# A change to a kernel

A Trainium2 kernel in raw Bass. Each change is traced through the code before it is run; then its result is given, and at the end why.

## The inputs

From the reference program:

~~~python
kernel_name = 'mk_seq_preln_d2_jaxref_r8_c55f4f'
~~~

The reference program's inputs, by name, type and shape:

~~~text
L0_attn_x: float32 [4, 1024, 128]
L0_attn_Wq: float32 [128, 128]
L0_attn_bq: float32 [128]
L0_attn_Wk: float32 [128, 128]
L0_attn_bk: float32 [128]
L0_attn_Wv: float32 [128, 128]
L0_attn_bv: float32 [128]
L0_attn_Wo: float32 [128, 128]
L0_attn_bo: float32 [128]
L0_ffn_W1: float32 [8, 128, 512]
L0_ffn_b1: float32 [8, 512]
L0_ffn_W2: float32 [8, 512, 128]
L0_ffn_b2: float32 [8, 128]
L0_ffn_Wr: float32 [128, 8]
L0_ffn_br: float32 [8]
L0_ffn_gamma: float32 [128]
L0_ffn_beta: float32 [128]
L1_attn_W_qkv: float32 [384, 128]
L1_attn_b_qkv: float32 [384]
L1_attn_W_out: float32 [128, 128]
L1_attn_b_out: float32 [128]
L1_ffn_gate_w: float32 [8, 128]
L1_ffn_w_gate: float32 [8, 128, 176]
L1_ffn_w_up: float32 [8, 128, 176]
L1_ffn_w_down: float32 [8, 176, 128]
L1_ffn_sw_gate: float32 [128, 352]
L1_ffn_sw_up: float32 [128, 352]
L1_ffn_sw_down: float32 [352, 128]
~~~

## The kernel

This version passes the check below. Parts that the changes do not touch are left out, as marked.

~~~python
from contextlib import ExitStack
import numpy as np
import concourse.bass as bass
from concourse import mybir
ALU = mybir.AluOpType
ACT = mybir.ActivationFunctionType
AX = mybir.AxisListType.X
F32 = mybir.dt.float32
BF16 = mybir.dt.bfloat16
I32 = mybir.dt.int32
U32 = mybir.dt.uint32
P = 128
B, SEQ, D = 4, 1024, 128
# ... lines 14 to 16 left out
IB = SEQ // P
CT = 4
CW = CT * P
# ... lines 20 to 105 left out
def setup(nc, k, inp, ln0):
    freed = []
    with ExitStack() as ctx:
# ... lines 109 to 138 left out
        def _(sp):
            for b in range(B):
                sp.dma_start(k.x[:, b * IB:(b + 1) * IB, :], xv[:, b * IB:(b + 1) * IB, :]).then_inc(x_in[b], 16)
# ... lines 142 to 180 left out
        def _(dve):
# ... lines 182 to 188 left out
            for b in range(B):
                dve.wait_ge(x_in[b], 16)
                for t in range(b * IB, (b + 1) * IB):
# ... lines 192 to 439 left out
                        mm = pe.matmul(v_ps[c % VB][:, t, :], rows(t), k.wv[layer][:, :], start=True, stop=True)
                    mm.then_inc(v_done, 1)
                if lead:
                    pe.wait_ge(cov_v, COV_V * b + 2)
                    pe.wait_ge(qcq_s, b * CB + 1)
                    pe.matmul(work_ps[:, D:D + 1], k.wk[1][:, :], mean_x[:, :], start=True, stop=True)
                    pe.matmul(work_ps[:, 0:D], gram_x[:, :], k.wk[1][:, :], start=True, stop=True).then_inc(cov_p, 1)
                    pe.wait_ge(cov_v, COV_V * b + 5)
                    pe.matmul(gramw_ps[:, :], k.wk[1][:, :], gram_w[:, :], start=True, stop=True).then_inc(cov_p, 1)
                    pe.wait_ge(cov_v, COV_V * b + 6)
                    pe.transpose(work_ps[0:H, 0:D], mean_bd[:, 0, :], k.ident[:, :]).then_inc(cov_p, 1)
                    pe.wait_ge(cov_v, COV_V * b + 8)
                    pe.matmul(work_ps[:, 0:D], mean_bdT[:, :], mean_bdT[:, :], start=True, stop=True).then_inc(cov_p, 1)
                    pe.wait_ge(cov_v, COV_V * b + 9)
                    for c in range(CB):
                        n = b * CB + c
                        pe.wait_ge(qcq_s, n + 1)
                        pe.wait_ge(q_s, CB + n + 1)
                        pe.matmul(work_ps[:, :], cov[:, :], qf[c][:, :], start=True, stop=True).then_inc(y_s, 1)
                        pe.wait_ge(est_v, 2 * n + 1)
                        pe.wait_ge(qcq_s, n + 2)
                        for t in range(CT):
                            pe.matmul(est_ps[:, t, 0:H], qcq[:, t * P:(t + 1) * P], k.head_of[:, :], start=True, stop=True)
                            mm = pe.matmul(est_ps[:, t, H:2 * H], qf[c][:, t * P:(t + 1) * P], mean_bd[:, 1, :], start=True, stop=True)
                        mm.then_inc(est_s, 1)
        @block.sync
        def _(sp):
            for c in range(CB):
                sp.nop().then_inc(stored[c], 1)
            def store(b):
                for c in range(CB):
                    n = b * CB + c
                    cols = slice(c * CW, (c + 1) * CW)
                    done = SPLITS * CB + SPLITS * n + SPLITS
                    sp.wait_ge(v_s, VB + n + 1)
                    sp.dma_start(k.v_rows[layer][bass.ds(n * CW, CW), :].rearrange("(t p) d -> p t d", p=P), vst[c][:, :, :]).then_inc(stored[c], 16)
                    sp.wait_ge(qsplit, done)
                    for s in range(SPLIT):
                        sp.dma_start(k.q_parts[s, bass.ds(b * D, D), cols], qp[c][:, s, :]).then_inc(stored[c], 16)
                    sp.wait_ge(ksplit, done)
                    for s in range(SPLIT):
                        sp.dma_start(k.k_parts[s, bass.ds(b * D, D), cols], kp[c][:, s, :]).then_inc(stored[c], 16)
            if layer == 0:
                def fill(x):
                    for rows, odd in ((slice(64, P), 0), (slice(0, 64), 1)):
                        cols = slice((2 * x + odd) * 2 * SEQ, (2 * x + odd + 1) * 2 * SEQ)
                        for dst, const in ((k.qs, k.fill[0]), (k.ks, k.fill[1])):
                            sp.dma_start(dst[rows, cols], const[rows, :]).then_inc(blank_s[x], 16)
                fill(0)
                store(0)
                fill(1)
                store(1)
                fill(2)
                store(2)
                fill(3)
                store(3)
                sp.wait_ge(blank_s[1], 64)
                load_pass0(sp, k, 1)
                sp.wait_ge(blank_s[2], 64)
                sp.wait_ge(blank_s[3], 64)
            else:
                with sp.Fori(0, B) as b:
                    store(b)
            for c in range(CB):
                sp.wait_ge(stored[c], free(B))
def load_pass0(queue, k, x):
    at_x = slice(x * G0 * HD, (x + 1) * G0 * HD)
    first = (x % 4) * (G0 * SEQ)
    pair_of = lambda part, e: part.rearrange("(e d a) t -> e d (a t)", e=2, a=2)[e:e + 1]
    pairs_of = lambda part, e: part.rearrange("y (e d a) t -> y e d (a t)", e=2, a=2)[:, e]
    arrived = k.kq_in[x % 2]
    for e in range(2):
        cols = slice(first + e * 2 * SEQ, first + (e + 1) * 2 * SEQ)
        for u, n in ((0, 3), (1, 3), (2, 2)):
            at = 64 * e + u * SPLIT * HD
            queue.dma_start(k.qs[at:at + n * HD, cols], pair_of(k.q_parts[u, at_x, :], e).broadcast_to([n, HD, 2 * SEQ])).then_inc(arrived, 16)
            queue.dma_start(k.ks[at:at + n * HD, cols], pairs_of(k.k_parts[0:n, at_x, :], e)).then_inc(arrived, 16)
        at = 64 * (1 - e)
        queue.dma_start(k.qs[at:at + HD, cols], pair_of(k.q_parts[2, at_x, :], e)).then_inc(arrived, 16)
        queue.dma_start(k.ks[at:at + HD, cols], pair_of(k.k_parts[2, at_x, :], e)).then_inc(arrived, 16)
# ... lines 520 to 531 stand in the diff
            return ctx.enter_context(nc.semaphore(f"a0_{name}"))
        def sb(name, shape, dt=F32):
            return ctx.enter_context(nc.sbuf_tensor(f"a0_{name}", shape, dt))
        qs, ks = k.qs, k.ks
        vst = sb("vst", [P, 2, IB, G * HD])
        vx = sb("vx", [P, IB, G * 32])
        mx, top = sb("mx", [P, 2, G * IB]), sb("top", [P, G * IB])
        parts, left = sb("parts", [G * IB, SPLIT, P], BF16), sb("left", [G * IB, P])
        den16, rec16 = sb("den16", [P, 2, 16]), sb("rec16", [P, 2, 16])
        eT = sb("eT", [P, 4, G, CW])
        num, rden = sb("num", [P, 2, CW]), sb("rden", [P, 2, CW])
        S = [ctx.enter_context(nc.psum_tensor(f"a0_S{i}", [P, CW], F32)) for i in range(4)]
        ST = [ctx.enter_context(nc.psum_tensor(f"a0_ST{i}", [P, CW], F32)) for i in range(2)]
        O = [ctx.enter_context(nc.psum_tensor(f"a0_O{i}", [P, CW], F32)) for i in range(2)]
        ones_s, v_in, max_in, packed_s = (sem(x) for x in ("ones", "v_in", "max_in", "packed"))
        kq_in = k.kq_in
        score_s, max_s, turn_s, part_s = sem("score"), sem("max"), sem("turn"), sem("part")
        sturn_s, e_done, pv, oc, ctx_s, vx_s = (sem(x) for x in ("sturn", "exp", "pv", "o_copied", "ctx", "vx"))
        den_in, rec_s, rden_in = sem("den_in"), sem("rec"), sem("rden_in")
        block = ctx.enter_context(nc.Block())
        def run(slot, lead=None):
            for p in range(-AHEAD, 0):
                slot(None, p)
            for p in range(NB_):
                slot(0, p)
            with lead.Fori(1, ITERS - 2) as it:
                for p in range(NB_):
                    slot(it, p)
            for it in (ITERS - 2, ITERS - 1):
                for p in range(NB_):
# ... lines 562 to 572 stand in the diff
        def topped(it, p, at):
            if it is None:
                return 0 if p == at - NA else None
            if p != at or (isinstance(it, int) and it + 1 >= ITERS):
                return None
# ... lines 578 to 584 stand in the diff
        DMAS_Q, DMAS_MAX, DMAS_REC = LOADS0, 2 * SPLIT, G + 1
        col = lambda j: (j % 2 * 2 + j // 2) * SEQ
        PARTS = 5
        @block.sync
        def _(sp):
            def load_v(x):
                sp.dma_start(vst[:, bass.ds(x % 2, 1), :, :].rearrange("p o i c -> p (o i) c"),
                             k.v_rows[0][bass.ds((x // 4) * SEQ, SEQ), bass.ds((x % 4) * (G * HD), G * HD)].rearrange("(i p) c -> p i c", p=P)).then_inc(v_in, 16)
            def store_max(x):
                sp.wait_ge(part_s, PARTS * x + PARTS)
                for s in range(SPLIT):
                    for e in range(2):
                        at = (HD if e else STACK) + s
                        sp.dma_start(qs[at:at + 1, half(x) + e * 2 * SEQ:half(x) + (e + 1) * 2 * SEQ].rearrange("o (c q) -> o c q", q=P),
                                     parts[16 * e:16 * e + 16, s, :]).then_inc(max_in, 16)
            def step(it):
                if it + 3 < ITERS:
                    sp.wait_ge(score_s, NA * it + (AHEAD + 2))
                    load_pass0(sp, k, it + 3)
                if it + 1 < ITERS:
                    sp.wait_ge(vx_s, 2 * it + 1)
                    load_v(it + 1)
                    store_max(it + 1)
            load_v(0)
            sp.wait_ge(kq_in[0], 16 * DMAS_Q)
            load_pass0(sp, k, 2)
            store_max(0)
            for it in range(ITERS):
                step(it)
            sp.wait_ge(max_in, 16 * DMAS_MAX * ITERS)
            sp.wait_ge(v_in, 16 * ITERS)
        @block.tensor
        def _(pe):
            def turn(x):
                pe.wait_ge(part_s, PARTS * x + 1)
                pe.transpose(S[0][0:G * IB, 3 * P:4 * P], top[:, :], k.ident[:, :]).then_inc(turn_s, 1)
            def slot(it, p):
                x, r, na = max_piece(it, p)
                if x is None and topped(it, p, TURNAT) is not None:
                    turn(topped(it, p, TURNAT))
                if x is not None and p % 2 == 0:
                    i, j0, lo, hi = A[r]
                    if r == 0:
                        pe.wait_ge(kq_in[x % 2], 16 * DMAS_Q * (x // 2 + 1))
                    if not (it is None and na < 4):
                        pe.wait_ge(max_s, na - 2)
                    if topped(it, p, TURNAT) is not None:
                        turn(topped(it, p, TURNAT))
                    diag = hi == (i + 1) * P
                    for j in (j0, j0 + 1):
                        rows = slice(64 * (j % 2), 64 * (j % 2) + 64)
                        mm = pe.matmul(S[j][:, 0:hi - lo], qs[rows, half(x) + col(j) + i * P:half(x) + col(j) + (i + 1) * P],
                                       ks[rows, half(x) + col(j) + lo:half(x) + col(j) + hi], start=True, stop=not diag)
                        if not diag:
                            mm.then_inc(score_s, 1)
                    if diag:
                        for j in (j0, j0 + 1):
                            pe.matmul(S[j][:, hi - lo - P:hi - lo], k.ident_b[:, :], k.causal_b[:, :],
                                      start=False, stop=True).then_inc(score_s, 1)
                if live(it):
                    hf, kb, lo, hi = GROUPS[p // G]
                    j = p % G
                    if p == 0:
                        pe.wait_ge(max_in, 16 * DMAS_MAX * (it + 1))
                    if not (isinstance(it, int) and it == 0 and p < 2):
                        pe.wait_ge(e_done, it * NB_ + (p - 1))
                    diag = lo == kb * P
                    mm = pe.matmul(ST[p % 2][:, 0:hi - lo], ks[:, half(it) + col(j) + kb * P:half(it) + col(j) + (kb + 1) * P],
                                   qs[:, half(it) + col(j) + lo:half(it) + col(j) + hi], start=True, stop=not diag)
                    if diag:
                        mm = pe.matmul(ST[p % 2][:, 0:P], k.causal_b[:, :], k.ident_b[:, :], start=False, stop=True)
                    mm.then_inc(sturn_s, 1)
                xv = it if p >= PV_LAG else before(it)
                if live(xv) and (p - PV_LAG) % G == 0:
                    gi = ((p - PV_LAG) % NB_) // G
                    hf, kb, lo, hi = GROUPS[gi]
                    pe.wait_ge(e_done, xv * NB_ + (G * gi + G))
                    if gi == 0:
                        pe.wait_ge(vx_s, 2 * xv + 1)
                    if hf == 1 and kb == IB // 2:
                        pe.wait_ge(vx_s, 2 * xv + 2)
                    if gi in (0, FIRST_HALF) and not (isinstance(xv, int) and xv == 0):
                        pe.wait_ge(oc, 2 * xv - (1 if gi == 0 else 0))
                    for j in range(G):
                        mm = pe.matmul(O[hf][32 * j:32 * j + 32, lo - hf * CW:hi - hf * CW], vx[:, kb, 32 * j:32 * j + 32],
                                       eT[:, gi % 4, j, 0:hi - lo], start=(kb == 0), stop=(kb == (hf + 1) * IB // 2 - 1))
                    mm.then_inc(pv, 1)
            for it, ps in [(None, range(-AHEAD, 0))] + [(it, range(NB_)) for it in range(ITERS)] + [(ITERS, range(NB_ // 2))]:
                for p in ps:
                    slot(it, p)
        @block.scalar
        def _(act):
            def slot(it, p):
                if live(it):
                    hf, kb, lo, hi = GROUPS[p // G]
                    gi = p // G
                    act.wait_ge(sturn_s, it * NB_ + (p + 1))
                    if p % G == 0 and not (isinstance(it, int) and it == 0 and gi < 4):
                        act.wait_ge(pv, it * NG + (gi - 3))
                    act.activation(eT[:, gi % 4, p % G, 0:hi - lo], ST[p % 2][:, 0:hi - lo], ACT.Exp, scale=SCALE0).then_inc(e_done, 1)
            for p in range(NB_):
                slot(0, p)
            with act.Fori(1, ITERS) as it:
                for p in range(NB_):
                    slot(it, p)
        @block.gpsimd
        def _(pool):
            vxv = vx[:, :, :].rearrange("p i (j c) -> p i j c", c=32)
            def copy_v(x, part):
                src = vst[:, bass.ds(x % 2, 1), part * IB // 2:(part + 1) * IB // 2, :].rearrange("p o i c -> p (o i) c")
                pool.tensor_copy(vxv[:, part * IB // 2:(part + 1) * IB // 2, :, 0:HD],
                                 src.rearrange("p i (j d) -> p i j d", d=HD)).then_inc(vx_s, 1)
            def normalize(x, hf):
                if hf == 0 and not (isinstance(x, int) and x < 4):
                    pool.wait_ge(packed_s, 16 * G * (x - 3))
                pool.wait_ge(rden_in, 16 * DMAS_REC * (2 * x + hf + 1))
                pool.tensor_tensor(ctxT[:, bass.ds(x % 4, 1), hf * CW:(hf + 1) * CW].rearrange("p o t -> p (o t)"),
                                   num[:, hf, :], rden[:, hf, :], ALU.mult).then_inc(ctx_s, 1)
            def gather(x, hf):
                pool.wait_ge(oc, 2 * x + hf + 1)
                pool.dma_start(den16[:, hf, :], num[HD::32, hf, :].rearrange("j (b c) -> j b c", c=16)).then_inc(den_in, 16)
            def spread(x, hf):
                pool.wait_ge(rec_s, 2 * x + hf + 1)
                pool.wait_ge(ctx_s, 2 * x + hf + 1)
                pool.dma_start(k.den_rows[hf].rearrange("j (b c) -> (j b) c", c=16), rec16[:, hf, :]).then_inc(rden_in, 16)
                pool.wait_ge(rden_in, 16 * (DMAS_REC * (2 * x + hf) + 1))
                for j in range(G):
                    pool.dma_start(rden[32 * j:32 * j + HD, hf, :], k.den_rows[hf, j:j + 1, :].broadcast_to([HD, CW])).then_inc(rden_in, 16)
            def pack(x):
                pool.wait_ge(ctx_s, 2 * x + 3)
                if x > 0:
                    pool.wait_ge(packed_s, 16 * G * x)
                for j in range(G):
                    h = (x % 4) * G + j
                    pool.dma_start(packed[h * HD:(h + 1) * HD, (x // 4) * SEQ:(x // 4 + 1) * SEQ],
                                 ctxT[32 * j:32 * j + HD, x % 4, :]).then_inc(packed_s, 16)
            def step(it):
                if it > 0:
                    pool.wait_ge(pv, NG * it)
                    copy_v(it, 1)
                    gather(it - 1, 1)
                    spread(it - 1, 1)
                gather(it, 0)
                if it > 0:
                    normalize(it - 1, 1)
                    pack(it - 1)
                if it + 1 < ITERS:
                    pool.wait_ge(v_in, 16 * it + 32)
                    pool.wait_ge(pv, NG * it + 8)
                    copy_v(it + 1, 0)
                spread(it, 0)
                normalize(it, 0)
            pool.memset(vx[:, :, :], 0.0).then_inc(ones_s, 1)
            pool.memset(rden[:, :, :], 1.0).then_inc(ctx_s, 1)
            pool.wait_ge(ones_s, 1)
            pool.memset(vxv[:, :, :, HD:HD + 1], 1.0).then_inc(ones_s, 1)
            pool.wait_ge(ones_s, 2)
            pool.wait_ge(v_in, 16)
            copy_v(0, 0)
            copy_v(0, 1)
            for it in range(ITERS):
                step(it)
            gather(ITERS - 1, 1)
            spread(ITERS - 1, 1)
            normalize(ITERS - 1, 1)
            pack(ITERS - 1)
            pool.wait_ge(packed_s, 16 * G * ITERS)
        @block.vector
        def _(dve):
            dve.memset(mx[:, 1, :], GONE)
            dve.drain()
            def slot(it, p):
                x = topped(it, p, TOPAT)
                if x is not None:
                    dve.wait_ge(max_s, NA * x + NA)
                    if not (isinstance(x, int) and x == 0):
                        dve.wait_ge(turn_s, x)
                    dve.tensor_tensor(top[:, :], mx[:, 0, :], mx[:, 1, :], ALU.max).then_inc(part_s, 1)
                turned = S[0][0:G * IB, 3 * P:4 * P]
                x = topped(it, p, TURNAT + 1)
                if x is not None:
                    dve.wait_ge(part_s, PARTS * x + 2)
                    dve.scalar_tensor_tensor(left[:, :], turned, -1.0, parts[:, 0, :], ALU.mult, ALU.subtract).then_inc(part_s, 1)
                x, r, na = max_piece(it, p)
                if x is not None:
                    i, j, lo, hi = A[r]
                    dve.wait_ge(score_s, na + 1)
                    if r == 0 and not (it is None and x == 0):
                        dve.wait_ge(part_s, PARTS * x - (PARTS - 1))
                    dve.tensor_reduce(mx[:, lo // CW, col(j) // P + i:col(j) // P + i + 1], S[j][:, 0:hi - lo], AX, ALU.max).then_inc(max_s, 1)
                x = topped(it, p, TURNAT)
                if x is not None:
                    dve.wait_ge(turn_s, x + 1)
# ... lines 778 to 788 stand in the diff
                for at, hf, y in ((COPY1, 1, before(it)), (COPY0, 0, it)):
                    if p == at and live(y):
                        dve.wait_ge(pv, NG * y + (FIRST_HALF if hf == 0 else NG))
                        if not (isinstance(y, int) and y == 0):
                            dve.wait_ge(ctx_s, 2 * y + hf)
                        dve.tensor_copy(num[:, hf, :], O[hf][:, :]).then_inc(oc, 1)
                for at, hf, y in ((RDEN1, 1, before(it)), (RDEN0, 0, it)):
                    if p == at and live(y):
                        dve.wait_ge(den_in, 16 * (2 * y + hf + 1))
                        if not (isinstance(y, int) and y == 0):
                            dve.wait_ge(rden_in, 16 * DMAS_REC * (2 * y + hf - 1))
                        dve.reciprocal(rec16[:, hf, :], den16[:, hf, :]).then_inc(rec_s, 1)
            run(slot, dve)
def out_project(nc, k, layer, ctx_all):
    with ExitStack() as ctx:
        def sem(name):
            return ctx.enter_context(nc.semaphore(f"o{layer}_{name}"))
        def sb(name, shape, dt=F32):
            return [ctx.enter_context(nc.sbuf_tensor(f"o{layer}_{name}{c}", shape, dt)) for c in range(CB)]
        def ps(name, shape):
            return [ctx.enter_context(nc.psum_tensor(f"o{layer}_{name}{c}", shape, F32)) for c in range(CB)]
        c_in, cT = sb("c_in", [P, CT, D]), sb("cT", [D, CW])
        cT_ps, y_ps = ps("cT_ps", [D, CW]), ps("y_ps", [P, CT, D])
        c_s, turned, cT_s, y_s, x_s, bias_s = (sem(x) for x in ("c", "turned", "cT", "y", "x", "bias"))
        block = ctx.enter_context(nc.Block())
        @block.gpsimd
        def _(pool):
            with pool.Fori(0, B) as b:
                for c in range(CB):
                    n = b * CB + c
                    pool.wait_ge(turned, n + 1)
                    quads = ctx_all[:, :, :].rearrange("p t d -> p (t d)").rearrange("p (b g i e) -> p b i g e", b=B, g=H // 4, i=IB)
                    pool.tensor_copy(c_in[c][:, :, :].rearrange("p t (g e) -> p t g e", g=H // 4),
                                     quads[:, bass.ds(b, 1), c * CT:(c + 1) * CT].rearrange("p o i g e -> p (o i) g e")).then_inc(c_s, 1)
                    x = k.x[:, bass.ds(n * CT, CT), :]
                    pool.tensor_tensor(x, x, k.bo_all[layer][:, :].rearrange("p (o d) -> p o d", o=1).broadcast_to([P, CT, D]), ALU.add).then_inc(bias_s, 1)
        @block.tensor
        def _(pe):
            for c in range(CB):
                pe.nop().then_inc(turned, 1)
                pe.nop().then_inc(y_s, 1)
            with pe.Fori(0, B) as b:
                for c in range(CB):
                    n = b * CB + c
                    pe.wait_ge(c_s, n + 1)
                    pe.wait_ge(cT_s, n + 1)
                    for t in range(CT):
                        mm = pe.transpose(cT_ps[c][:, t * P:(t + 1) * P], c_in[c][:, t, :], k.ident[:, :])
                    mm.then_inc(turned, 1)
                for c in range(CB):
                    n = b * CB + c
                    pe.wait_ge(cT_s, CB + n + 1)
                    pe.wait_ge(x_s, n + 1)
                    for t in range(CT):
                        mm = pe.matmul(y_ps[c][:, t, :], cT[c][:, t * P:(t + 1) * P], k.wo[layer][:, :], start=True, stop=True)
                    mm.then_inc(y_s, 1)
        @block.scalar
        def _(act):
            for c in range(CB):
                act.nop().then_inc(cT_s, 1)
            with act.Fori(0, B) as b:
                for c in range(CB):
                    n = b * CB + c
                    act.wait_ge(turned, CB + n + 1)
                    act.wait_ge(y_s, n + 1)
                    act.activation(cT[c][:, :], cT_ps[c][:, :], ACT.Copy).then_inc(cT_s, 1)
        @block.vector
        def _(dve):
            for c in range(CB):
                dve.nop().then_inc(x_s, 1)
            with dve.Fori(0, B) as b:
                for c in range(CB):
                    n = b * CB + c
                    dve.wait_ge(bias_s, n + 1)
                    dve.wait_ge(y_s, CB + n + 1)
                    at = bass.ds(n * CT, CT)
                    dve.tensor_tensor(k.x[:, at, :], y_ps[c][:, :, :], k.x[:, at, :], ALU.add).then_inc(x_s, 1)
def attention1(nc, k, search, ctx_all):
    UN, QU, GU = 64, 16, 8
    ITERS, TOTAL = NT * H // UN, NT * H
    QUADS, GROUPS = TOTAL // 4, TOTAL // 8
    PAIRS, PAIR = B * H // 4, 4 * IB
# ... lines 871 to 876 left out
    with ExitStack() as ctx:
# ... lines 878 to 883 left out
        v = sb("v", [P, 2, IB, 4 * (HD + 1)])
# ... lines 885 to 916 left out
        S = [ctx.enter_context(nc.psum_tensor(f"a1_S{i}", [P, SEQ], F32)) for i in range(2)]
# ... lines 918 to 937 left out
        PV_PARTS = ((0, 3), (3, 6), (6, IB))
# ... lines 939 to 947 left out
        def _(sp):
# ... lines 949 to 960 left out
            def store_max(q):
# ... lines 962 to 964 left out
                m, i = q // IB, q % IB
                rows = qs[STACK:ROWS, m % 2 * 4 * SEQ:(m % 2 + 1) * 4 * SEQ].rearrange("s (h i g r) -> s h i g r", h=4, i=IB, g=4)
# ... lines 967 to 971 left out
            sp.dma_start(ks[STACK:ROWS, :].rearrange("s (h t) -> s h t", t=P),
                         ones_b[:, :].rearrange("s (o t) -> s o t", o=1).broadcast_to([SPLIT, 8 * IB, P])).then_inc(ones_in, 16)
# ... lines 974 to 977 left out
            for m in range(PAIRS):
                for i in range(IB):
                    store_max(m * IB + i)
# ... lines 981 to 984 left out
                    if i == 4 and 0 < m < PAIRS - 1:
                        sp.wait_ge(pv, IB * m + 1)
# ... lines 987 to 990 left out
        def _(pe):
# ... lines 992 to 994 left out
            def slot(it, h):
                n = lagged(it, h, 0, UN, TOTAL)
                if n is not None:
# ... lines 998 to 1001 left out
                    for lo in range(0, SEQ, CW):
                        mm = pe.matmul(S[h % 2][:, lo:lo + CW], qs[0:STACK, tile(h):tile(h) + P], ks[0:STACK, base(h) + lo:base(h) + lo + CW],
                                       start=True, stop=True)
                    mm.then_inc(s_done, 1)
                for piece, (kb0, kb1) in enumerate(PV_PARTS):
# ... lines 1007 to 1016 left out
                    for kb in range(kb0, kb1):
                        for j in range(4):
                            mm = pe.matmul(O[32 * j:32 * j + HD + 1, :], v[:, h0 // PAIR, kb, j * (HD + 1):(j + 1) * (HD + 1)],
                                           eT[:, h0 % RING + j, kb * P:(kb + 1) * P], start=(kb == 0), stop=(kb == IB - 1))
                    if kb1 == IB:
# ... lines 1022 to 1031 left out
                if lagged(it, h, OTL, UN, TOTAL) is not None and ends(h, OTL):
# ... lines 1033 to 1036 left out
                    pe.wait_ge(checked, min(latest, GROUPS) if isinstance(it, int) else latest)
                    pe.transpose(OT[:, 0:P], oT[((h - OTL) // 4) % 2][:, :], k.ident[:, :]).then_inc(ot, 1)
                if lagged(it, h, TURN, UN, TOTAL) is not None:
# ... lines 1040 to 1047 left out
                    for kb in range(IB):
                        block_of = slice(kb * P, (kb + 1) * P)
                        pe.matmul(ST[:, block_of], ks[:, base(hl) + kb * P:base(hl) + (kb + 1) * P], qs[:, tile(hl):tile(hl) + P], start=True, stop=False)
# ... lines 1051 to 1359 left out
def experts0(nc, k, inp, packed, ln1):
    UPS, MS = FC0 * CB, 2 * B
    with ExitStack() as ctx:
# ... lines 1363 to 1400 left out
        with nc.Block() as block:
# ... lines 1402 to 1476 left out
            def _(act):
                def deviation(b):
                    act.wait_ge(var_s, b + 1)
                    act.activation(std[:, b * IB:(b + 1) * IB], var[:, b * IB:(b + 1) * IB], ACT.Sqrt).then_inc(std_s, 1)
# ... lines 1481 to 1494 left out
            def _(dve):
# ... lines 1496 to 1505 left out
                def add_stats(n):
# ... lines 1507 to 1515 left out
                    if n % CB == CB - 1:
                        of_batch = slice(n // CB * IB, (n // CB + 1) * IB)
                        dve.drain()
                        dve.tensor_scalar(var[:, of_batch], mv[:, of_batch, 1], LN_EPS, None, ALU.add).then_inc(var_s, 1)
                def norm_add(n):
                    tiles = slice(n * CT, (n + 1) * CT)
                    if n % CB == 0:
                        of_batch = slice(n // CB * IB, (n // CB + 1) * IB)
# ... lines 1524 to 1707 left out
def experts1(nc, k, inp, out):
# ... lines 1709 to 1716 left out
    with ExitStack() as ctx:
# ... lines 1718 to 1738 left out
        G_ps, U_ps, W_ps, Y_ps = ps("G", [P, CW]), ps("U", [P, CW]), ps("W", [P, CW]), ps("Y", [P, CW])
# ... lines 1740 to 2000 left out
~~~

## The check

Each version is built for the chip and then run in the instruction-level simulator with its race detector on. The run must end, and the outputs must be finite and agree with the reference within bounds. A version can fail by a data race, a semaphore race, a deadlock, NaN or inf, wrong values, a read of memory that it has not written, or a refusal by the build. The simulator fills memory that was never written with NaN and refuses most reads of bytes that still belong to an earlier tile.

## Change 1, to the kernel above

~~~diff
--- before.py
+++ after.py
@@ -520,12 +520,19 @@
 def attention0(nc, k, ctxT, packed):
     G = 4
     ITERS = B * (H // G)
-    A = [(i, j, lo, min(lo + CW, (i + 1) * P)) for i in range(IB) for lo in range(0, (i + 1) * P, CW) for j in range(G)]
+    LEAD = 4
     GROUPS = [(hf, kb, max(hf * CW, kb * P), (hf + 1) * CW) for hf in range(2) for kb in range((hf + 1) * IB // 2)]
+    strips = [(i, lo, min(lo + CW, (i + 1) * P)) for i in range(IB) for lo in range(0, (i + 1) * P, CW)]
+    A = []
+    for g in range(len(GROUPS)):
+        hf, kb, lo, hi = GROUPS[(g - LEAD) % len(GROUPS)]
+        strip = next(s for s in strips if s[2] - s[1] == hi - lo)
+        strips.remove(strip)
+        A += [(strip[0], j, strip[1], strip[2]) for j in range(G)]
     NA, NG = len(A), len(GROUPS)
     NB_ = G * NG
     FIRST_HALF = (IB // 2)
-    AHEAD = NA + NA // 2
+    AHEAD = NA + G * LEAD
     assert NA == NB_
     with ExitStack() as ctx:
         def sem(name):
@@ -562,11 +569,12 @@
                     slot(it, p)
             for p in range(NB_ // 2):
                 slot(ITERS, p)
+        SPLIT_AT = NA - G * LEAD
         def max_piece(it, p):
             if it is None:
                 n = AHEAD + p
                 return n // NA, n % NA, n
-            x, r = (it + 1, p + NA // 2) if p < NA // 2 else (it + 2, p - NA // 2)
+            x, r = (it + 1, p + G * LEAD) if p < SPLIT_AT else (it + 2, p - SPLIT_AT)
             return (None, None, None) if isinstance(it, int) and x >= ITERS else (x, r, it * NB_ + (AHEAD + p))
         def live(it):
             return it is not None and not (isinstance(it, int) and it >= ITERS)
@@ -578,7 +586,7 @@
             return it + 1
         before = lambda it: None if it is None or (isinstance(it, int) and it == 0) else it - 1
         half = lambda x: (x % 4) * (G * SEQ)
-        TOPAT, TURNAT = NA // 2, NA // 2 + 4
+        TOPAT, TURNAT = SPLIT_AT, SPLIT_AT + 4
         PV_LAG = G + 2
         COPY0, RDEN0 = G * FIRST_HALF + 4, G * FIRST_HALF + 14
         COPY1, RDEN1 = 4, 14
@@ -778,11 +786,11 @@
                     if not (isinstance(x, int) and x == 0):
                         dve.wait_ge(max_in, 16 * DMAS_MAX * x)
                     dve.tensor_scalar(parts[:, 0, :], turned, -1.0, None, ALU.mult).then_inc(part_s, 1)
-                x = topped(it, p, TURNAT + 2)
+                x = topped(it, p, TURNAT + 1)
                 if x is not None:
                     dve.wait_ge(part_s, PARTS * x + 3)
                     dve.tensor_copy(parts[:, 1, :], left[:, :]).then_inc(part_s, 1)
-                x = topped(it, p, TURNAT + 3)
+                x = topped(it, p, TURNAT + 2)
                 if x is not None:
                     dve.wait_ge(part_s, PARTS * x + 4)
                     dve.tensor_tensor(parts[:, 2, :], left[:, :], parts[:, 1, :], ALU.subtract).then_inc(part_s, 1)
~~~

### Trace

1. The hunks, in order.
- Hunk 1: `LEAD = 4`; `A` is rebuilt from `strips`, matched by width to `GROUPS[(g - LEAD) % 12]`; `AHEAD` goes from 72 to `NA + 16 = 64`. Touches the order of writes to `S[0..3]`, columns of `mx`, `score_s`, `max_s`, and the wait in sync `step`.
- Hunk 2: `SPLIT_AT = 48 - 16 = 32`; `max_piece` switches pass at p = 32 instead of 24. Touches `kq_in`, `part_s`.
- Hunk 3: `TOPAT, TURNAT` go from 24, 28 to 32, 36. Touches `top`, `S[0]` columns 384:512, `turn_s`.
- Hunk 4: the writes of `parts[:, 1]` and `parts[:, 2]` move to p = 37 and 38. Touches `part_s`, `left`, `parts`.

2. Building `A`. With IB = 8, CW = 512, `GROUPS` widths are 512, 384, 256, 128 (hf 0), then 512 ×4 (kb 0..3), 512, 384, 256, 128 (kb 4..7). Strips: (0,0,128), (1,0,256), (2,0,384), (3,0,512), then for i = 4..7 (i,0,512) with (4,512,640), (5,512,768), (6,512,896), (7,512,1024). Both lists hold six of 512 and two each of 384, 256, 128, so `next` always finds a strip. g = 0 takes `GROUPS[8]`, width 512. The order:
- r 0–3: (3,0,512), diagonal, width 512
- r 4–7: (2,0,384), diagonal, width 384
- r 8–11: (1,0,256); r 12–15: (0,0,128)
- r 16–35: (4,0,512), (5,0,512), (6,0,512), (7,0,512), (7,512,1024)
- r 36–47: (6,512,896), (5,512,768), (4,512,640).
All 12 strips appear once, NA = 48 = NB_, the assert holds. `mx[:, lo // CW, col(j) // P + i]` gets the same set of columns, in another order.

3. Is `na` still consistent with `x` and `r`? For p < 32: `na = 48*it + 64 + p = 48*(it+1) + (p + 16)`. For p ≥ 32: `48*it + 64 + p = 48*(it+2) + (p - 32)`. Both equal `48*x + r`. The prologue covers n = 0..63: pass 0 whole and r 0..15 of pass 1, and it = 0, p = 0 continues at r = 16. AHEAD and SPLIT_AT are even, so `p % 2 == 0` still gives even r and j0 in {0, 2}. The counts agree.

4. `topped` in the prologue: `p == at - NA`. TOPAT gives p = −16, n = 48, r = 0 of pass 1; TURNAT gives p = −12, r = 4. In steady state `top` is at p = 32 (r = 0) and the turn at p = 36 (r = 4), the same offsets as before. `dve.wait_ge(max_s, NA * x + NA)` at p = 32 waits for the reduce of r = 47 at p = 31. The r = 0 wait `part_s >= 5x - 4` for x = it + 2 is `5(it+1) + 1`, the `top` just issued. Met.

5. The turn shares `S[0]` with the scores: `pe.transpose(S[0][0:G * IB, 3 * P:4 * P], top, ...)` writes partitions 0–31, columns 384:512. Could it overwrite scores of r = 0, which now fill 0:512? At TURNAT, `pe.wait_ge(max_s, na - 2)` with na = 48x + 4 needs 48x + 2 reduces, that is r = 0 and r = 1 done. The transpose is issued after that wait, so the reduce of `S[0]` is complete. The strip at r = 4 has width 384, its diagonal matmul writes `hi - lo - P:hi - lo` = 256:384, so nothing at r = 4 lands on 384:512. The next `S[0]` write, r = 8, has width 256 and also stays clear.

6. Bank conflict on `S[0]`: do DVE's reads of `turned` overlap a PE write to that bank? PE writes `S[0]` at r = 4 (p = 36) and r = 8 (p = 40).
- First read, `tensor_scalar(parts[:, 0, :], turned, ...)`, stands at p = 36 after the reduce block, behind `dve.wait_ge(score_s, na + 1)` with na + 1 = 48x + 5. r = 4 is diagonal, so the increments sit on the causal matmuls, j = 0 first; count 48x + 5 is the last `S[0]` write of r = 4. PE then writes `S[1]`, `ST`, `O`, other banks.
- Second read, `scalar_tensor_tensor(left, turned, ...)`, stands at p = 37 before the reduce of r = 5. PE's r = 8 write waits for `max_s >= 48x + 6`, the reduce of r = 5, issued after it on DVE. The Trainium skill, page "PSUM — Partial Sum Buffer", states that the VectorE queue is strict FIFO, and this position in the slot is not altered by the diff.
The bank is held apart by those two waits.

7. Written bits: the fp32 transpose touches quadrant 0 of `S[0]`, then the r = 4 matmul with `start=True` clears the bank's bits and sets columns 0:384; the `start=False` causal matmul adds on 256:384, where they are set. By the same page, `first_mm` clears bits and keeps data, so `turned` survives.

8. Hunk 4, order of `part_s` on DVE for pass x. p = 32: `top` gives 5x + 1. p = 36: `parts[:, 0]` gives 5x + 2. p = 37: `left` waits 5x + 2, gives 5x + 3; reduce; the TURNAT block is skipped; the moved block waits `PARTS * x + 3`, copies `left`, gives 5x + 4. p = 38: waits 5x + 4, gives 5x + 5. Each read of `left` or `parts[:, 1]` follows its writer's increment; no wait needs a later instruction. Prologue: p = −12, −11, −11, −10. `store_max(x - 1)` reading `parts` is covered by `max_in >= 96x` before `parts[:, 0]`, and the chain carries it on.

9. Sync `step(it)`: `score_s >= 48*it + 66 = 48(it+1) + 18`, reached at it, p = 0, as the old 74 was. `load_pass0(it + 3)` fills the quarter `(it - 1) % 4`, whose last `ST` read is at it − 1, p = 47, earlier on PE; the Trainium skill, page "TensorE: Matmul & The Clock Gate", states that matmuls complete in program order. Semaphore side: the load raises `kq_in[(it+1) % 2]`; PE's wait on it for x = it + 1 stands at it − 1, p = 32, or n = 48 for it = 0, before score 66. Ordered. `store_max(it + 1)` needs 5(it+1) + 5, made at it, p = 38; PE's matching `max_in` wait for it + 1 comes at the next p = 0. PE's earlier `max_in` wait, at it, p = 0, precedes the turn, so a later store cannot fill it.

10. The tail, ITERS depending on H (left out). At it = ITERS − 2, p ≥ 32, x = ITERS gives None; `topped` gives ITERS − 1, so the `x is None` branch turns at p = 36. `turn` waits for `top`, which waited for all reduces, so `S[0]` is free; the previous `turned` reads were a pass earlier. `dve`'s `Fori(1, ITERS - 2)` has x ≤ ITERS − 1. At ITERS − 1 both helpers return None; the final half range has no pieces.

11. Deadlock: `COPY0` = 20, `RDEN0` = 30, `COPY1`, `RDEN1` are unchanged and wait on `pv`, `den_in`, `rden_in`, `ctx_s`. PE's turn at p = 36 needs `top` at DVE p = 32, which needs scores up to PE p = 30. Pool's `pv >= 12*it + 8` arrives from PE p = 34. No cycle forms. No new buffers, operands or engines appear.

12. Weighing. No fault was found. The riskiest new access is the transpose into `S[0]` columns 384:512 now that r = 0 is 512 wide; `pe.wait_ge(max_s, na - 2)` closes it, and the 384-wide strip at r = 4 leaves the turned values alone. The maxima are the same set in another order. The forecast is a pass.

Verdict before the run: it passes the check (chance of passing: 88 in 100).

### Result

The version passed the check. It also gave the right result on a Trainium2 chip.

## Why change 1 passed

A near version failed with a data race:

~~~text
PsumBankConflict: PSUM bank conflict (core 0): DVE READ(a0_S0) and the earlier PE WRITE(a0_S0) both use PSUM bank 0, partitions 0-31, and nothing orders them: the earlier instruction is PE instruction #179 and engine DVE is only synchronized with PE instructions through #175.
Prior Instruction I-1295 :  PE Matmult out=[dt.float32@a0_S0_set+256:[[512, 128], [1, 128]]] in=[dt.bfloat16@causal_b_set:[[128, 128], [1, 128]], dt.bfloat16@ident_b_set:[[128, 128], [1, 128]]] start_tensor_calc=False stop_tensor_calc=True tile_size=(128, 128) tile_position=(0, 0)  update:S[a0_score]++1
[cut]
~~~

From that version to this one:

~~~diff
--- before.py
+++ after.py
@@ -587,5 +587,5 @@
         before = lambda it: None if it is None or (isinstance(it, int) and it == 0) else it - 1
         half = lambda x: (x % 4) * (G * SEQ)
-        TOPAT, TURNAT = SPLIT_AT, SPLIT_AT + 2
+        TOPAT, TURNAT = SPLIT_AT, SPLIT_AT + 4
         PV_LAG = G + 2
         COPY0, RDEN0 = G * FIRST_HALF + 4, G * FIRST_HALF + 14
@@ -638,5 +638,4 @@
                         pe.wait_ge(max_s, na - 2)
                     if topped(it, p, TURNAT) is not None:
-                        pe.wait_ge(max_s, na - 1)
                         turn(topped(it, p, TURNAT))
                     diag = hi == (i + 1) * P
@@ -788,9 +787,9 @@
                         dve.wait_ge(max_in, 16 * DMAS_MAX * x)
                     dve.tensor_scalar(parts[:, 0, :], turned, -1.0, None, ALU.mult).then_inc(part_s, 1)
-                x = topped(it, p, TURNAT + 2)
+                x = topped(it, p, TURNAT + 1)
                 if x is not None:
                     dve.wait_ge(part_s, PARTS * x + 3)
                     dve.tensor_copy(parts[:, 1, :], left[:, :]).then_inc(part_s, 1)
-                x = topped(it, p, TURNAT + 3)
+                x = topped(it, p, TURNAT + 2)
                 if x is not None:
                     dve.wait_ge(part_s, PARTS * x + 4)
~~~

The weak place is `turned = S[0][0:G * IB, 3 * P:4 * P]`, which shares a bank with the scores. The Trainium skill, page "PSUM — Partial Sum Buffer", states that two engines on one bank and quadrant collide even at disjoint columns, and the message applies that rule.

The deciding line is `TURNAT = SPLIT_AT + 4`, which puts the turn at r = 4. VectorE first reads `turned` behind `dve.wait_ge(score_s, na + 1)`, count 48x + 5, the causal matmul on `S[0]`. The next `S[0]` write, r = 8, waits for `max_s` 48x + 6, the reduce of r = 5, issued after both reads.

With `SPLIT_AT + 2` the turn was at r = 2. The extra `pe.wait_ge(max_s, na - 1)` only kept the transpose behind the reduce of r = 0. The reads then followed score 48x + 3, while the r = 4 write needed only `max_s` 48x + 2, which was met before them. Nothing ordered the two.

The message names a `causal_b` matmul at `a0_S0_set+256`, 128 columns. That fits columns 256:384 of the 384-wide strip at r = 4, and partitions 0-31 fit `turned`. The message names VectorE as the reader, but its instruction is cut; both reads of `turned`, the `tensor_scalar` into `parts[:, 0, :]` and the `scalar_tensor_tensor` into `left`, follow only score 48x + 3 in that version.

The trace in hindsight. The forecast was right, and step 6 decided it with the two waits at 48x + 5 and 48x + 6.

Step 2 is false from r = 20: "r 16–35: (4,0,512), (5,0,512), (6,0,512), (7,0,512), (7,512,1024)" and "r 36–47: (6,512,896), (5,512,768), (4,512,640)". For g = 4..7 the widths come from `GROUPS[0..3]`: 512, 384, 256, 128. So r 16–31 holds (4,0,512), (6,512,896), (5,512,768), (4,512,640), and r 32–47 holds (5,0,512), (6,0,512), (7,0,512), (7,512,1024). No later step used that order.

Step 8 took `SPLIT` as 3 and step 9 took `G0` as 4 without their lines being printed; step 10 argued in terms of `ITERS`, because `H` is left out.

To carry over. When a schedule change moves a scratch result that shares a PSUM bank with recurring matmul outputs, check that every VectorE read of it falls after a wait on the last TensorE write to that bank and before the increment that releases the next write; disjoint columns do not protect it.
